# A change to a kernel

A Trainium2 kernel in raw Bass. Each change is traced through the code before it is run; then its result is given, and at the end why.

## The inputs

From the reference program:

~~~python
kernel_name = 'mk_recurrent_d2_jaxref_r8_50f9f7'
~~~

The reference program's inputs, by name, type and shape:

~~~text
L0_attn_x: float32 [8, 256, 256]
L0_attn_W_qkv: float32 [256, 768]
L0_attn_W_o: float32 [256, 256]
L0_ffn_W1: float32 [1024, 256]
L0_ffn_W2: float32 [256, 1024]
L0_ffn_W3: float32 [1024, 256]
L1_attn_wq: float32 [2048, 256]
L1_attn_wk: float32 [2048, 256]
L1_attn_wv: float32 [2048, 256]
L1_attn_wo: float32 [256, 2048]
L1_attn_q_norm_w: float32 [128]
L1_attn_k_norm_w: float32 [128]
L1_attn_rope_cos: float32 [256, 64]
L1_attn_rope_sin: float32 [256, 64]
L1_ffn_gate_w: float32 [16, 256]
L1_ffn_gate_b: float32 [16]
L1_ffn_w1_shared: float32 [256, 176]
L1_ffn_w2_shared: float32 [176, 256]
L1_ffn_w3_shared: float32 [256, 176]
L1_ffn_w1_routed: float32 [16, 256, 176]
L1_ffn_w2_routed: float32 [16, 176, 256]
L1_ffn_w3_routed: float32 [16, 256, 176]
~~~

## The kernel

This version passes the check below. Parts that the changes do not touch are left out, as marked.

~~~python
import concourse.bass as bass
from concourse import mybir
from contextlib import ExitStack
import math
F32 = mybir.dt.float32
F32R = mybir.dt.float32r
I32 = mybir.dt.int32
BF16 = mybir.dt.bfloat16
ALU = mybir.AluOpType
ACT = mybir.ActivationFunctionType
AX = mybir.AxisListType
P = 128
NB, T, D = 8, 256, 256
TT, KD = T // P, D // P
# ... lines 15 to 20 left out
NJ = FF // P
H1, E1 = 16, 128
# ... lines 23 to 30 stand in the diff
GROUP = 4
NG1 = (NTILE + GROUP - 1) // GROUP
# ... lines 33 to 38 stand in the diff
    ctx = ExitStack()
    with ctx:
        def sem(name):
            return ctx.enter_context(nc.semaphore(name))
        def sb(name, shape, dt=F32, stack=ctx):
            return stack.enter_context(nc.sbuf_tensor(name, shape, dt))
        banks = [ctx.enter_context(nc.psum_tensor(f"bank{i}", [P, 512], F32)) for i in range(2)]
        six = ctx.enter_context(nc.psum_tensor("six", [P, 6, 512], F32))
        trio, more = six[:, 0:3, :], six[:, 3:6, :]
        xs_all = sb("x_all", [P, NT, D])
# ... lines 49 to 59 left out
        def region(start, end):
            at = [start]
            def put(name, shape, dt=F32):
                size = math.prod(shape[1:]) * (2 if dt == BF16 else 4)
                t = nc.alloc_sbuf_tensor_at(name, shape, dt, offset=at[0])
                at[0] += (size + 31) // 32 * 32
                assert at[0] <= end, (name, at[0], end)
                return t
            return put
        LOW, XT_END, LATE, TOP = 52224, 52224 + 3 * 16384, 193536, 229344
        ATT_END = 32768
        raw = region(LOW - 16384, LOW)("raw", [P, 2, 2048])
        sa = region(LOW - 16384, LOW)
        had_h, had_l = sa("had_h", [P, NJ // 2, 2 * D], F32R), sa("had_l", [P, NJ // 2, 2 * D], F32R)
        sa = region(LOW, LATE)
        wqk_h, wqk_l = sa("wqk_h", [P, KD, 4 * P], F32R), sa("wqk_l", [P, KD, 4 * P], F32R)
        qkc = sa("qkc", [P, 4, T])
# ... lines 77 to 82 stand in the diff
        w2_a = sa("w2_a", [P, NJ * D])
# ... lines 84 to 88 left out
        xn0 = sa("xn0", [P, 2, TT, D])
# ... lines 90 to 92 left out
        zeros = sa("zeros", [P, 2 * D])
        sa = region(XT_END + ATT_END, LATE)
# ... lines 95 to 113 left out
        gate_bias, before = sa("gate_bias", [P, NE]), sa("before", [P, NE, NE])
# ... lines 115 to 126 left out
        sc = region(LOW, XT_END)
        xT1h, xT1l = sc("xT1h", [P, KD, NB * T], F32R), sc("xT1l", [P, KD, NB * T], F32R)
        g1 = sc("g1", [P, NT, D])
        own_h, own_l = (part[:, :, (NB - 1) * T:NB * T] for part in (xT1h, xT1l))
# ... lines 131 to 144 stand in the diff
        bw = ((bw0_h, bw0_l), (bw1_h, bw1_l))
# ... lines 146 to 155 left out
        sbb = region(LATE + 4 * 4096, TOP)
        yg = sbb("yg", [P, 2, TOPK, D])
# ... lines 158 to 168 stand in the diff
        consts_made, pow_made = sem("consts_made"), sem("pow_made")
        wa_hi, wa_lo = sem("wa_hi"), sem("wa_lo")
        fw_step, fw_lo, fw_done, w2_hi, w2_lo = (sem(n) for n in (
            "fw_step", "fw_lo", "fw_done", "w2_hi", "w2_lo"))
        xT0_ps, qk0_ps, v0_ps, s0_ps, nmaxT_ps, sT0_ps, y0_ps, yT0_ps, o0_ps, up_ps, down_ps = (sem(n) for n in (
            "xT0_ps", "qk0_ps", "v0_ps", "s0_ps", "nmaxT_ps", "sT0_ps", "y0_ps", "yT0_ps", "o0_ps", "up_ps",
            "down_ps"))
        yt0_sb, yq0_ps = sem("yt0_sb"), sem("yq0_ps")
        xT1_ps, lgT_ps, lg_ps, pos_ps = (sem(n) for n in ("xT1_ps", "lgT_ps", "lg_ps", "pos_ps"))
        xT0h_sb, qk_sb, qB_sb, v0_sb, exp0, yT0h_sb, th0_sb, hidh_sb = (sem(n) for n in (
            "xT0h_sb", "qk_sb", "qB_sb", "v0_sb", "exp0", "yT0h_sb", "th0_sb", "hidh_sb"))
        qk_spread = [sem("qk_spread0"), sem("qk_spread1")]
        thf_sb, xT1h_sb, lgT_sb, rth_sb = (sem(n) for n in ("thf_sb", "xT1h_sb", "lgT_sb", "rth_sb"))
        xT1_stored = sem("xT1_stored")
        xT1_loaded = [sem(f"xT1_loaded{b}") for b in range(NB - 1)]
        st0_sb, mv0_sb, ve0_sb, rs0_sb, xn0_sb = (sem(n) for n in ("st0_sb", "mv0_sb", "ve0_sb", "rs0_sb", "xn0_sb"))
        st1_sb, mv1_sb, ve1_sb, rs1_sb, xn1_sb = (sem(n) for n in ("st1_sb", "mv1_sb", "ve1_sb", "rs1_sb", "xn1_sb"))
        xT0l_sb, xT1l_sb, max0, z0_sb, hid_sb, hidl_sb = (sem(n) for n in (
            "xT0l_sb", "xT1l_sb", "max0", "z0_sb", "hid_sb", "hidl_sb"))
        rden0_sb, y0_sb, yT0l_sb, gf_sb, sgf_sb, x1_sb, route, slot_sb = (sem(n) for n in (
            "rden0_sb", "y0_sb", "yT0l_sb", "gf_sb", "sgf_sb", "x1_sb", "route", "slot_sb"))
        cells_cleared, slots_sb = sem("cells_cleared"), sem("slots_sb")
        cells_sent = [sem("cells_sent_even"), sem("cells_sent_odd")]
        qk1_ps, v1_ps, qT1_ps, kT1_ps, s1_ps, y1_ps, yT1_ps, o1_ps = (sem(n) for n in (
            "qk1_ps", "v1_ps", "qT1_ps", "kT1_ps", "s1_ps", "y1_ps", "yT1_ps", "o1_ps"))
        xs_sb, sq_sb, v1_sb, qT1_sb, tanh1, exp1, yT1h_sb, bw_hi = (sem(n) for n in (
            "xs_sb", "sq_sb", "v1_sb", "qT1_sb", "tanh1", "exp1", "yT1h_sb", "bw_hi"))
# ... lines 196 to 205 stand in the diff
        xT_sb, h2_sb, u2_sb, th2_sb, z2_sb, zT_sb, y2_sb = (sem(n) for n in (
            "xT_sb", "h2_sb", "u2_sb", "th2_sb", "z2_sb", "zT_sb", "y2_sb"))
# ... lines 208 to 221 stand in the diff
            eng.wait_ge(s, value)
        A_LOADS = 1
        def raw_ready(eng, n):
            eng.wait_ge(raw_loaded[n % 2], 16 * (n // 2 + 1))
# ... lines 226 to 235 left out
        hadamard, stairs32 = y0[:, 0, 0:P], y0[:, 1, :].rearrange("p (s k) -> p s k", s=2)
        block = ctx.enter_context(nc.Block())
        @block.sync
        def _(sp):
            sp.dma_start(xs_all[:, 0:TT, :], x[0].rearrange("(t p) d -> p t d", p=P)).then_inc(x0_loaded, 16)
            sp.dma_start(ident[:], ident_c).then_inc(ident_loaded, 16)
            sp.dma_start(q_row[:], q_row_c).then_inc(ident_loaded, 16)
            sp.dma_start(wqk_full[:].rearrange("p k c -> p (k c)"), pack_qk).then_inc(qk_loaded, 16)
            sp.dma_start(wvo_full[:], pack_vo).then_inc(vo_loaded, 16)
# ... lines 245 to 247 left out
                      .then_inc(ffn_loaded[n], 16)
# ... lines 249 to 256 stand in the diff
                for h in range(GH):
# ... lines 258 to 261 left out
            sp.wait_ge(consts_loaded, 16 * N_CONST)
# ... lines 263 to 275 left out
            def clear_cells(b):
                sp.wait_ge(pow_made, 5)
                after(sp, cells_cleared, 16 * b)
                sp.dma_start(rows_dram.rearrange("(e c p q) d -> c p e (q d)", e=NE + 1, c=NB, p=P)[b],
                             zeros[:].unsqueeze(1).to_broadcast([P, NE + 1, 2 * D])).then_inc(cells_cleared, 16)
            clear_cells(0)
            sp.wait_ge(fw_lo, 1)
            sp.dma_start(xs_all[:, NT // 2:NT, :],
# ... lines 284 to 291 stand in the diff
                sp.wait_ge(xT1l_sb, b + 1)
                for s, part in enumerate((xT1h_c, xT1l_c)):
                    sp.dma_start(xT1_dram[s, b],
                                 part[:].bitcast(F32).rearrange("p k t -> p (k t)")).then_inc(xT1_stored, 16)
# ... lines 296 to 306 stand in the diff
            sp.wait_ge(up_ps, NJ * last)
            for part in qk_spread:
                sp.wait_ge(part, 16 * GH * NB)
            sp.wait_ge(xT1_stored, 32 * (last - 1))
            for b in range(last - 1):
                load_norm(b, 0)
# ... lines 313 to 338 stand in the diff
                return nc.values_load_multi_w_load_instructions(
# ... lines 340 to 347 stand in the diff
                load_rows(j, j, c[j])
            for g in range(1, NG1 + 2):
                first = max(0, GROUP * (g - 2))
                c = cells(first, min(NTILE, GROUP * (g + 1)) - first)
# ... lines 352 to 359 stand in the diff
                    sp.wait_ge(bw_hi, 4 * (2 * w + n + 1))
                    sp.wait_ge(bw_lo, 4 * (2 * w + n + 1))
                    half = (A_LOADS + n) % 2
                    sp.dma_start(raw[:, half, :], pack_attn[bass.ds(2 * w + n + 2, 1)].rearrange("a p n -> p (a n)"))\
                      .then_inc(raw_loaded[half], 16)
# ... lines 365 to 370 left out
        def _(pe):
# ... lines 372 to 676 left out
            pe.wait_ge(ident_loaded, 32)
# ... lines 678 to 693 left out
            def shared_up(m):
# ... lines 695 to 698 left out
                w = [v[:].rearrange("p (k c) -> p k c", k=KD) for v in (sh_h, sh_l)]
# ... lines 700 to 704 left out
            def rows_T(i, j):
                pe.wait_ge(xg_loaded[j], 16 * (i // GROUP + 1))
                after(pe, xTl_sb, i - 1)
                for k in range(KD):
                    last = pe.transpose(six[:, j % 2, k * P:(k + 1) * P], xg[:, j, k * P:(k + 1) * P], ident[:])
                last.then_inc(xg_ps, 1)
# ... lines 711 to 722 stand in the diff
            def hidden_T(m, r):
                pe.wait_ge(z2_sb, m + 1)
                after(pe, zT_sb, m - 1)
# ... lines 726 to 741 stand in the diff
                    logits_T(t, six[:, 1, :], (own_h, own_l))
# ... lines 743 to 750 left out
                    tables_T(six[:, 0, :])
# ... lines 752 to 758 stand in the diff
                    hidden_T(m - 1, (m - 1) % 2)
            pe.wait_ge(tables_made, 1)
            expert_of = experts_of_tiles(mybir.EngineType.PE)
            pe.wait_ge(rth_sb, NB)
# ... lines 763 to 775 stand in the diff
            hidden_T(m - 1, (m - 1) % 2)
            expert_down(m - 1, (m - 1) % 2, expert_of(NTILE - 1))
# ... lines 778 to 858 left out
            def unit_pair(w, first):
                for i in range(2 * NB):
# ... lines 861 to 863 left out
                    after(pe, v1_sb, n)
# ... lines 865 to 871 stand in the diff
                            pe.wait_ge(yT1l_sb, n - 2)
# ... lines 873 to 876 left out
                    if not first or i >= 2:
                        mix1(n - 2, i - 2)
                    pe.wait_ge(xs_sb, 2 * n + 2)
                    if not first or i >= 3:
                        project_o(n - 3, i - 3)
                    if not first or i >= 1:
# ... lines 883 to 905 left out
        def _(act):
            def qk_hi(n):
                act.wait_ge(qk_loaded, 16)
                act.activation(qk_half(wqk_h, n), qk_half(wqk_full, n), ACT.Copy).then_inc(wa_hi, 1)
            def vo_hi():
                act.wait_ge(vo_loaded, 16)
                act.activation(wvo_h[:], wvo_full[:], ACT.Copy).then_inc(wa_hi, 1)
            def norm_T0(b):
                act.wait_ge(xT0_ps, b + 1)
                act.activation(xT0h[b % 2][:].rearrange("p k t -> p (k t)"), norm_bank(b), ACT.Copy).then_inc(xT0h_sb, 1)
            def query_key(b, s):
# ... lines 917 to 919 left out
                act.activation(qkc[:, 2 * s:2 * s + 2, :].rearrange("p n t -> p (n t)"), qk_bank(b, s),
                               ACT.Copy, scale=1.0 if s else float(E0) ** -0.5).then_inc(qk_sb, 1)
# ... lines 922 to 927 left out
            def heads_T(b, g):
                act.wait_ge(y0_ps, 4 * b + g + 1)
                after(act, yq0_ps, 4 * b + g - 1)
                act.activation(yt0[:, g % 2, :], six[:, 4, 0:T], ACT.Copy).then_inc(yt0_sb, 1)
            def out_T(b):
                act.wait_ge(yT0_ps, b + 1)
                act.activation(yT0h[:].rearrange("p k t -> p (k t)"), banks[0][:, :], ACT.Copy).then_inc(yT0h_sb, 1)
# ... lines 935 to 939 left out
            def hidden_hi(b, j):
                act.wait_ge(hid_sb, 8 * b + j + 1)
                after(act, down_ps, 8 * b + j - 3)
                act.activation(hid_h[:, j % 4, :], hid[:, j % 2, :], ACT.Copy).then_inc(hidh_sb, 1)
# ... lines 944 to 947 left out
            def norm_T1(b, bank):
# ... lines 949 to 951 left out
                act.activation(xT1h_c[:].rearrange("p k t -> p (k t)"), bank, ACT.Copy).then_inc(xT1h_sb, 1)
            def norm_T1_last(b, bank):
                act.wait_ge(xT1_ps, b + 1)
                act.activation(own_h, bank.rearrange("p (k t) -> p k t", k=KD), ACT.Copy).then_inc(xT1h_sb, 1)
            def logits_T(b, bank):
                act.wait_ge(lgT_ps, b + 1)
                act.activation(lgT[:], bank[:, 0:T], ACT.Copy).then_inc(lgT_sb, 1)
# ... lines 959 to 962 left out
            def ffn_hi(w, full, n):
                act.wait_ge(ffn_loaded[n], 32)
                act.activation(ffn_half(w, n), ffn_half(full, n), ACT.Copy).then_inc(wa_hi, 1)
            def hadamard_hi():
                act.wait_ge(fw_step, 2)
                act.activation(had_h[:].rearrange("p j d -> p (j d)"),
                               xs_all[:, NT // 2:NT, :].rearrange("p t d -> p (t d)"), ACT.Copy).then_inc(w2_hi, 1)
            def down_hi(i):
                act.wait_ge(fw_done, i + 1)
                act.activation(w2_h[:, 2 * i:2 * i + 2, :].rearrange("p j d -> p (j d)"), HAD_BANK[i],
                               ACT.Copy, scale=0.25 * float(FF) ** -0.5).then_inc(w2_hi, 1)
            def values(b, par, bank=banks[1][:, :]):
                act.wait_ge(v0_ps, b + 1)
# ... lines 976 to 981 stand in the diff
                hidden_hi(0, 0)
# ... lines 983 to 1012 left out
            def batch(b, par, final):
# ... lines 1014 to 1017 left out
                gate_out(t)
# ... lines 1019 to 1027 stand in the diff
                hidden_hi(b, 0)
                exps(b, 1)
# ... lines 1030 to 1072 left out
            def shared_tanh(m):
# ... lines 1074 to 1076 left out
                act.activation(th2[:, r, :], o[:, 0:HE], ACT.Tanh, scale=0.5).then_inc(th2_sb, 1)
            def shared_hidden_T(m, r):
                act.wait_ge(z2_ps, m + 1)
                after(act, down2_ps, m - 1)
                act.activation(zT[:, r, :, :].rearrange("p c t -> p (c t)"), six[:, 2 + r, 0:2 * P], ACT.Copy)\
                   .then_inc(zT_sb, 1)
            def expert_linear(m, r):
                act.wait_ge(up2_ps, m + 1)
                act.wait_ge(z2_sb, m - 1)
                act.activation(h2[:, r, :], banks[r][:, HE:2 * HE], ACT.Copy).then_inc(h2_sb, 1)
            def expert_tanh(m, r):
                act.wait_ge(u2_sb, m + 1)
                act.activation(th2[:, r, :], banks[r][:, 0:HE], ACT.Tanh, scale=0.5).then_inc(th2_sb, 1)
            def rows_T(i, r):
                act.wait_ge(xg_ps, i + 1)
                after(act, up2_ps, NS + i - 1)
                act.activation(xTh[:, r, :, :].rearrange("p k t -> p (k t)"), six[:, r, 0:KD * P], ACT.Copy).then_inc(xT_sb, 1)
# ... lines 1094 to 1102 stand in the diff
                    act.wait_ge(raw_loaded[raw_half], (v - par) * 8 + 16 * ((A_LOADS + par) // 2 + 1))
                    after(act, o1_ps, NB * (v - 1))
                c = slice(512 * q, 512 * q + 512)
                act.activation(bw[par][0][:, c], raw[:, raw_half, c], ACT.Copy).then_inc(bw_hi, 1)
            for m in range(NS):
                if m == 3:
                    logits_T(t, six[:, 1, :])
                if m == NS - 2:
                    act.wait_ge(tables_made, 1)
                    expert_of = experts_of_tiles(mybir.EngineType.Activation)
# ... lines 1113 to 1117 left out
                if m >= 2:
# ... lines 1119 to 1125 stand in the diff
            rows_T(0, 0)
            rows_T(1, 1)
            for i in range(NTILE):
                m = NS + i
                expert_linear(m, m % 2)
                if i < NTILE - 2:
                    up_parts(i + 2, i % 2)
                    rows_T(i + 2, i % 2)
# ... lines 1134 to 1141 stand in the diff
                act.wait_ge(rstd_sb, n + 1)
# ... lines 1143 to 1153 left out
            def step(n, i, first, last_unit, next_unit, final):
                def live(lag):
                    return not first or i >= lag
                for tt in range(TT):
# ... lines 1158 to 1160 left out
                    act.activation(xs[:, i % 2, tt, :, :, :].rearrange("p s h e -> p (s h e)"), banks[tt][:, :],
                                   ACT.Copy).then_inc(xs_sb, 1)
                act.wait_ge(v1_ps, n + 1)
                if first and i == 0:
                    act.wait_ge(pow_made, N_POW + 7)
                act.activation(v1[:, i % 4, :, :, 0:E1], banks[0][:, :].rearrange("p (t h e) -> p t h e", t=TT, h=2),
                               ACT.Copy).then_inc(v1_sb, 1)
# ... lines 1168 to 1209 left out
        def _(dve):
# ... lines 1211 to 1216 left out
            def lo(out, full, hi):
                return dve.tensor_tensor(out=out, in0=full, in1=f32(hi), op=ALU.subtract)
# ... lines 1219 to 1311 left out
            def router(b, part, bank=banks[1]):
# ... lines 1313 to 1354 left out
                if part == 6:
# ... lines 1356 to 1358 left out
                    dve.tensor_copy(slots_all[:, bass.ds(TT * b, TT), :], r_slot4[:]).then_inc(slots_sb, 1)
            def qk_lo(n):
                dve.wait_ge(wa_hi, n + 1)
                lo(qk_half(wqk_l, n), qk_half(wqk_full, n), qk_half(wqk_h, n)).then_inc(wa_lo, 1)
            def vo_lo():
                dve.wait_ge(wa_hi, 3)
                lo(wvo_l[:], wvo_full[:], wvo_h[:]).then_inc(wa_lo, 1)
            def ffn_lo(count, wl, full, wh, n):
                dve.wait_ge(wa_hi, count)
                lo(ffn_half(wl, n), ffn_half(full, n), ffn_half(wh, n)).then_inc(wa_lo, 1)
            def hadamard_lo():
                dve.wait_ge(w2_hi, 1)
                lo(had_l[:].rearrange("p j d -> p (j d)"), xs_all[:, NT // 2:NT, :].rearrange("p t d -> p (t d)"),
                   had_h[:].rearrange("p j d -> p (j d)")).then_inc(fw_lo, 1)
            def down_lo(i):
                dve.wait_ge(w2_hi, i + 2)
                c = slice(2 * i, 2 * i + 2)
                dve.scalar_tensor_tensor(out=w2_l[:, c, :].rearrange("p j d -> p (j d)"), in0=HAD_BANK[i],
                                         scalar=0.25 * float(FF) ** -0.5,
# ... lines 1378 to 1384 stand in the diff
                dve.wait_ge(x_loaded, 16 * N_X)
                dve.tensor_tensor(out=strict_b[:], in0=tri_mul[:], in1=ident[:], op=ALU.subtract)
# ... lines 1387 to 1425 left out
            def batch(b, final):
# ... lines 1427 to 1455 left out
                    stats(b + 2, st0, mv0, ve0, st0_sb, mv0_sb, ve0_sb)
# ... lines 1457 to 1464 stand in the diff
                heads_out(b, 2)
# ... lines 1466 to 1492 left out
            dve.wait_ge(consts_loaded, 16 * N_CONST)
# ... lines 1494 to 1498 left out
            dve.wait_ge(later_loaded, 16 * N_LATER)
# ... lines 1500 to 1503 left out
            def unit_lo(v, par, q):
# ... lines 1505 to 1507 left out
                lo(bw[par][1][:, c], raw[:, half, c], bw[par][0][:, c]).then_inc(bw_lo, 1)
# ... lines 1509 to 1532 left out
            def tables_row(bank):
                dve.wait_ge(tile_rows, 1)
                dve.tensor_copy(tile_row[0:1, :], bank[0:1, 0:NG1 * GROUP + NG1 * GROUP // PACK]).then_inc(tables_made, 1)
            def shared_hidden(m):
                r = m % 2
                dve.wait_ge(th2_sb, m + 1)
                dve.scalar_tensor_tensor(out=u2[:, r, :], in0=th2[:, r, :], scalar=1.0, in1=banks[r][:, 0:HE],
                                         op0=ALU.add, op1=ALU.mult).then_inc(u2_sb, 1)
            def shared_product(m):
# ... lines 1542 to 1544 left out
                dve.tensor_tensor(out=z2[:, r, 0:HE], in0=u2[:, r, :], in1=banks[r][:, HE:2 * HE], op=ALU.mult)\
                   .then_inc(z2_sb, 1)
# ... lines 1547 to 1561 stand in the diff
            def expert_silu(m, r):
                dve.wait_ge(th2_sb, m + 1)
                dve.wait_ge(u2_sb, m + 1)
                dve.wait_ge(z2_ps, m - 1)
                dve.scalar_tensor_tensor(out=z2[:, r, 0:HE], in0=th2[:, r, :], scalar=1.0, in1=banks[r][:, 0:HE],
                                         op0=ALU.add, op1=ALU.mult).then_inc(z2_sb, 1)
            dve.memset(z2[:, :, HE:2 * P], 0.0)
            for m in range(NS):
# ... lines 1570 to 1598 left out
            rows_lo(1, 1)
# ... lines 1600 to 1616 stand in the diff
                dve.tensor_tensor(out=sq[:, tt, :], in0=x_qk, in1=x_qk, op=ALU.mult).then_inc(sq_sb, 1)
# ... lines 1618 to 1624 left out
            def key_T(n, i, unit):
                dve.wait_ge(kT1_ps, n + 1)
                dve.tensor_tensor(out=kT1[:, i % 2, :, :], in0=more[:, 2, :].rearrange("p (h t) -> p h t", h=2),
                                  in1=qk_scale[:, bass.ds(2 * unit, 2)].unsqueeze(2).to_broadcast([P, 2, T]),
# ... lines 1629 to 1696 left out
            dve.wait_ge(pow_made, N_POW + 6)
# ... lines 1698 to 1715 left out
        def _(pool):
# ... lines 1717 to 1724 left out
            pool.wait_ge(pow_made, 4)
# ... lines 1726 to 1732 stand in the diff
            def residual(b):
                pool.wait_ge(sgf_sb, b + 1)
                xb = xs_all[:, bass.ds(2 * b, TT), :]
                pool.tensor_tensor(out=xb, in0=gate0[:], in1=xb, op=ALU.add).then_inc(x1_sb, 1)
            def hidden_lo(b, j):
# ... lines 1738 to 1743 stand in the diff
                for n in range(first, first + count):
                    tt, k = n // TOPK, n % TOPK
                    pool.indirect_dma_start(
                        out=rows_dram,
                        out_offset=bass.IndirectOffsetOnAxis(ap=slots_all[:, TT * b + tt, k:k + 1], axis=0),
                        in_=(xn1_even, xn1_odd)[b % 2][:, tt, :], in_offset=None, bounds_check=CELLS * P - 1,
                        oob_is_err=False).then_inc(cells_sent[b % 2], 16)
            def batch(b, first, final):
# ... lines 1752 to 1758 stand in the diff
                hidden_lo(b, 2)
                if first:
# ... lines 1761 to 1777 left out
            pool.wait_ge(later_loaded, 16 * N_LATER)
# ... lines 1779 to 1781 left out
            pool.wait_ge(pow_made, N_POW + 2)
            pool.tensor_tensor(out=cosT_sb[:], in0=cosT_sb[:], in1=sinT_sb[:], op=ALU.add).then_inc(pow_made, 1)
            pool.wait_ge(pow_made, N_POW + 3)
            pool.tensor_tensor(out=cosT_sb[:], in0=cosT_sb[:], in1=col[0], op=ALU.mult).then_inc(pow_made, 1)
            pool.wait_ge(pow_made, N_POW + 4)
            pool.tensor_tensor(out=cosT_sb[:], in0=cosT_sb[:], in1=col[1], op=ALU.mult).then_inc(pow_made, 1)
            pool.wait_ge(pow_made, N_POW + 5)
            pool.tensor_scalar(out=qk_scale[:], in0=cosT_sb[:], scalar1=float(E1) ** -0.5 / CAP, scalar2=0.0,
                               op0=ALU.mult, op1=ALU.add).then_inc(pow_made, 1)
            pool.wait_ge(pow_made, N_POW + 6)
# ... lines 1792 to 1817 left out
            def unit_pair(w, first):
                for i in range(2 * NB):
# ... lines 1820 to 1823 left out
                    if n == 0:
                        for j in range(GROUP):
                            pool.wait_ge(y2_stored[j], 16 * ((NTILE - 1 - j) // GROUP + 1))
                    if n < 2 * NT:
                        fetch_rows(n)
            def fetch_rows(u):
                v = u // 2
                after(pool, g1_sb, TOPK * (v - 1))
                for k in range(u % 2 * 2, u % 2 * 2 + 2):
                    pool.indirect_dma_start(
                        out=yg[:, v % 2, k, :], out_offset=None, in_=rows_dram,
# ... lines 1835 to 1843 stand in the diff
                up_parts(i, i % 2)
            pool.wait_ge(down2_ps, NS + NTILE)
# ... lines 1846 to 1850 left out
def _layouts(x, W_qkv, W_o, W1, W2, W3, wq, wk, wv, wo, gate_w, w1s, w2s, w3s, w1r, w2r, w3r):
# ... lines 1852 to 1871 left out
    return dict(pack_qk=qk, pack_vo=np.concatenate(vo, 1),
                pack_w1=chunks(np.ascontiguousarray(W1.T)).reshape(P, -1),
                pack_w3=chunks(np.ascontiguousarray(W3.T)).reshape(P, -1),
                pack_w2=chunks(np.ascontiguousarray(W2.T)).reshape(P, -1),
                pack_attn=np.stack(attn), pack_shared=expert(w1s, w3s, w2s),
                pack_experts=np.stack([expert(w1r[e], w3r[e], w2r[e]) for e in range(NE)]))
# ... lines 1878 to 1880 left out
def _constants():
# ... lines 1882 to 1884 left out
    hadamard = np.array([[1.0]])
    while hadamard.shape[0] < P:
        hadamard = np.block([[hadamard, hadamard], [hadamard, -hadamard]])
# ... lines 1888 to 1897 left out
    before = np.broadcast_to((np.arange(NE)[None, :] < np.arange(NE)[:, None]), (P, NE, NE))
# ... lines 1899 to 1925 left out
~~~

## The check

Each version is built for the chip and then run in the instruction-level simulator with its race detector on. The run must end, and the outputs must be finite and agree with the reference within bounds. A version can fail by a data race, a semaphore race, a deadlock, NaN or inf, wrong values, a read of memory that it has not written, or a refusal by the build. The simulator fills memory that was never written with NaN and refuses most reads of bytes that still belong to an earlier tile. The race detector takes semaphore waits and drains, with what follows from them, as order. Queue order serves between TensorE's matmuls and transposes, except in the row-tile case below; on another engine it does not order a compute instruction's write after an earlier compute instruction's read, whatever the distance. It also counts as data races, when nothing orders them, two engines on one PSUM bank and 32-partition quadrant, reads included; two matmuls from different row tiles of one tiling mode into one bank and quadrant; and two Pool instructions in which different Q7 cores both read or both write the same 16 partitions, the cores being counted from each operand's start partition. A wait on an engine's compute instruction covers its earlier compute instructions. Most reads of SBUF or PSUM bytes last written under another tensor's name are refused, padding included.

## Change 1, to the kernel above

~~~diff
--- before.py
+++ after.py
@@ -23,8 +23,8 @@
 NU = H1 // 2
 CAP = 50.0
 NE, TOPK, HE = 16, 4, 176
-UW = KD * 2 * HE
-EW = UW + 2 * D
+UW, DW = KD * 2 * HE, 2 * D
+EW = UW + DW
 NS = NT
 CELLS = (NE + 1) * NT
 NTILE = TOPK * NT + NE - 1
@@ -33,6 +33,7 @@
 PACK = 4
 ROUTE = 18
 UNIT0 = NTILE - 7
+STAGED = (4, 4, 4, 4)
 LN_EPS, RMS_EPS = 1e-5, 1e-6
 def build(nc, x, pack_qk, pack_vo, pack_w1, pack_w3, pack_w2, pack_attn, pack_experts, pack_shared, gate_b, q_norm, k_norm,
           rope_cosT, rope_sinT, ident_c, hadamard_c, stairs_c, tri_mul_c, q_row_c, k_rows_c, before_c, route_c, out):
@@ -77,6 +78,9 @@
         xT0h_even, xT0l_even = sa("xT0h_even", [P, KD, T], F32R), sa("xT0l_even", [P, KD, T], F32R)
         w1_h, w1_l = sa("w1_h", [P, KD, FF], F32R), sa("w1_l", [P, KD, FF], F32R)
         w3_h, w3_l = sa("w3_h", [P, KD, FF], F32R), sa("w3_l", [P, KD, FF], F32R)
+        stage_full = region(XT_END, LATE)("stage_full", [P, 4, DW])
+        stage_l = region(XT_END, LATE)("stage_l", [P, 4, DW], F32R)
+        stage_h = region(LOW - 4 * DW * 4, LOW)("stage_h", [P, 4, DW], F32R)
         wqk_full = region(LOW + 4096, LATE)("wqk_full", [P, KD, 4 * P])
         w1_full, w3_full = (region(LOW + at, LATE)(name, [P, KD, FF]) for name, at in (
             ("w1_full", 3 * 8192), ("w3_full", 5 * 8192)))
@@ -131,14 +135,19 @@
         sc = region(XT_END, LATE)
         sh_h, sh_l = sc("sh_h", [P, KD * 2 * HE], F32R), sc("sh_l", [P, KD * 2 * HE], F32R)
         up_h = region(XT_END, LATE)("up_h", [P, 2, UW], F32R)
-        experts = sc("experts", [P, NE, EW])
-        h2, u2, th2 = sc("h2", [P, 2, HE]), sc("u2", [P, 2, HE]), sc("th2", [P, 2, HE])
-        z2, zT = sc("z2", [P, 2, 2 * P]), sc("zT", [P, 2, 2, P])
+        ex_up, ex_dn = sc("ex_up", [P, NE, UW]), sc("ex_dn", [P, NE, DW], F32R)
+        th2, z2 = sc("th2", [P, 2, HE]), sc("z2", [P, 2, 2 * P])
+        zT = sc("zT", [P, 2, 2, P])
+        zTh = region(XT_END + 4 * (2 * UW + NE * EW + 2 * HE + 4 * P), LATE)("zTh", [P, 2, 2, P], F32R)
+        u2 = region(XT_END + 4 * (2 * UW + NE * EW + 2 * HE + 8 * P), LATE)("u2", [P, 2, HE])
+        h2, zTl_even = sc("h2", [P, 2, HE]), sc("zTl_even", [P, 2, P], F32R)
         sc = region(LATE, TOP)
         bw0_h, bw0_l = sc("bw0_h", [P, 2048], F32R), sc("bw0_l", [P, 2048], F32R)
         xg, y2 = sc("xg", [P, GROUP, D]), sc("y2", [P, GROUP, D])
         xTh, xTl = sc("xTh", [P, 2, KD, P], F32R), sc("xTl", [P, 2, KD, P], F32R)
         up_l = sc("up_l", [P, 2, UW], F32R)
+        zTl = (zTl_even, sc("zTl_odd", [P, 2, P], F32R))
+        dn_l = [region(LOW - 16384 + 4 * c, LOW)(f"dn_l{n}", [P, DW], F32R) for n, c in enumerate((0, EW, UW))]
         sbb = region(XT_END, LATE)
         s_acc = sbb("s_acc", [P, NT, D])
         bw1_h, bw1_l = sbb("bw1_h", [P, 2048], F32R), sbb("bw1_l", [P, 2048], F32R)
@@ -158,11 +167,12 @@
         th_g = sbb("th_g", [P, TT * D])
         cells_dram = nc.dram_tensor("cells_scratch", [CELLS, P, D], F32).ap()
         rows_dram = cells_dram.rearrange("c p d -> (c p) d")
+        dn_dram = nc.dram_tensor("dn_scratch", [2, NE, P, DW], F32).ap()
         xT1_dram = nc.dram_tensor("xT1_scratch", [2, NB, P, KD * T], F32).ap()
         x0_loaded, x_loaded, later_loaded, consts_loaded = (sem(n) for n in (
             "x0_loaded", "x_loaded", "later_loaded", "consts_loaded"))
-        ident_loaded, qk_loaded, vo_loaded, w2_loaded = (sem(n) for n in (
-            "ident_loaded", "qk_loaded", "vo_loaded", "w2_loaded"))
+        ident_loaded, qk_loaded, vo_loaded, stage_loaded = (sem(n) for n in (
+            "ident_loaded", "qk_loaded", "vo_loaded", "stage_loaded"))
         ffn_loaded = [sem("ffn_half0_loaded"), sem("ffn_half1_loaded")]
         raw_loaded = [sem("raw_loaded0"), sem("raw_loaded1")]
         out_stored = sem("out_stored")
@@ -196,10 +206,12 @@
         ssq_sb, msq_sb, rstd_sb, qn_sb, masked1 = (sem(n) for n in ("ssq_sb", "msq_sb", "rstd_sb", "qn_sb", "masked1"))
         kT1_sb, rden1_sb, y1_sb, yT1l_sb, acc1, bw_lo = (sem(n) for n in (
             "kT1_sb", "rden1_sb", "y1_sb", "yT1l_sb", "acc1", "bw_lo"))
-        sh_hi, sh_lo, tile_rows, tables_made, experts_loaded = (sem(n) for n in (
-            "sh_hi", "sh_lo", "tile_rows", "tables_made", "experts_loaded"))
+        ex_hi, ex_lo, tile_rows, tables_made, experts_loaded = (sem(n) for n in (
+            "ex_hi", "ex_lo", "tile_rows", "tables_made", "experts_loaded"))
         TABLE_STEPS = 12
-        xTl_sb, up_hi, up_lo, yr_sb = sem("xTl_sb"), sem("up_hi"), sem("up_lo"), sem("yr_sb")
+        xTl_sb, zTh_sb = sem("xTl_sb"), sem("zTh_sb")
+        dn_made, dn_stored = sem("dn_made"), sem("dn_stored")
+        dn_loaded = [sem(f"dn_loaded{n}") for n in range(3)]
         xg_loaded = [sem(f"xg_loaded{j}") for j in range(GROUP)]
         y2_stored = [sem(f"y2_stored{j}") for j in range(GROUP)]
         xg_ps, up2_ps, z2_ps, down2_ps = (sem(n) for n in ("xg_ps", "up2_ps", "z2_ps", "down2_ps"))
@@ -208,14 +220,18 @@
         yg_loaded = [sem(f"yg_loaded{n}") for n in range(4)]
         g1_sb, thg_sb, gate_sb, so_sb, o_sb_made = (sem(n) for n in (
             "g1_sb", "thg_sb", "gate_sb", "so_sb", "o_sb_made"))
-        N_CONST, N_W2, N_X, N_LATER, N_POW = 2, 2, 4, 6, 5
+        N_CONST, N_W2, N_X, N_LATER, N_POW, N_EXPERT = 2, 2, 4, 6, 5, 6
         def experts_of_tiles(engine):
             packed = nc.values_load_multi_w_load_instructions(
                 tile_pack[0:1, :], engines=[engine], min_val=0, max_val=NE ** PACK - 1,
                 skip_runtime_bounds_check_because="four numbers of experts, each under sixteen, as base-16 digits")[1]
             return lambda i: (packed[i // PACK] >> (4 * (i % PACK))) & (NE - 1)
-        def weights(e, first, count):
-            return experts[:, bass.ds(e, 1), first:first + count].rearrange("p a n -> p (a n)")
+        def weights(w, e, first, count):
+            return w[:, bass.ds(e, 1), first:first + count].rearrange("p a n -> p (a n)")
+        def staged(r):
+            return range(sum(STAGED[:r]), sum(STAGED[:r + 1]))
+        def parts_made(r):
+            return r + sum(STAGED[:r])
         def after(eng, s, value):
             if isinstance(value, int) and value <= 0:
                 return
@@ -249,8 +265,8 @@
             load_ffn(0)
             sp.dma_start(stairs32, stairs_c).then_inc(consts_loaded, 16)
             sp.dma_start(kA.rearrange("p g t -> p (g t)"), k_rows_c).then_inc(consts_loaded, 16)
-            sp.dma_start(hadamard[:], hadamard_c).then_inc(w2_loaded, 16)
-            sp.dma_start(w2_a[:], pack_w2).then_inc(w2_loaded, 16)
+            sp.dma_start(hadamard[:], hadamard_c).then_inc(stage_loaded, 16)
+            sp.dma_start(w2_a[:], pack_w2).then_inc(stage_loaded, 16)
             def spread(b, u):
                 sp.wait_ge(qk_sb, 2 * b + 2)
                 after(sp, sT0_ps, 4 * (b - 1) + 2 * u + 2)
@@ -284,8 +300,19 @@
                          x[NB // 2:NB].rearrange("b (t p) d -> p (b t) d", p=P)).then_inc(later_loaded, 16)
             sp.wait_ge(fw_done, 4)
             sp.dma_start(raw[:, 0, 0:EW], pack_shared).then_inc(raw_loaded[0], 16)
-            sp.dma_start(raw[:, 1, :], pack_attn[0]).then_inc(raw_loaded[1], 16)
+            def load_down(r):
+                e = staged(r)
+                sp.dma_start(stage_full[:], pack_experts[e[0]:e[-1] + 1, :, UW:EW].rearrange("e p n -> p e n"))\
+                  .then_inc(stage_loaded, 16)
+            def store_down(r):
+                e = staged(r)
+                sp.wait_ge(dn_made, parts_made(r + 1))
+                for s, part in enumerate((stage_h, stage_l)):
+                    sp.dma_start(dn_dram[s, e[0]:e[-1] + 1].rearrange("e p n -> p e n"),
+                                 part[:].bitcast(F32)).then_inc(dn_stored, 16)
+                sp.wait_ge(dn_stored, 32 * (r + 1))
             spread(1, 0)
+            load_down(0)
             clear_cells(1)
             spread(1, 1)
             def store_norm(b):
@@ -296,11 +323,20 @@
             def load_norm(b, s):
                 sp.dma_start((xT1h, xT1l)[s][:, :, b * T:(b + 1) * T].bitcast(F32),
                              xT1_dram[s, b].rearrange("p (k t) -> p k t", k=KD)).then_inc(xT1_loaded[b], 16)
-            def load_expert(e):
-                sp.dma_start(experts[:, e, :], pack_experts[e]).then_inc(experts_loaded, 16)
+            def load_experts(first, end):
+                sp.dma_start(ex_up[:, first:end, :], pack_experts[first:end, :, 0:UW].rearrange("e p n -> p e n"))\
+                  .then_inc(experts_loaded, 16)
+                sp.dma_start(ex_dn[:, first:end, :].bitcast(F32), dn_dram[0, first:end].rearrange("e p n -> p e n"))\
+                  .then_inc(experts_loaded, 16)
             last = NB - 1
             for b in range(1, last):
                 spread(b + 1, 0)
+                if b <= len(STAGED):
+                    store_down(b - 1)
+                if b < len(STAGED):
+                    load_down(b)
+                if b == len(STAGED):
+                    sp.dma_start(raw[:, 1, :], pack_attn[0]).then_inc(raw_loaded[1], 16)
                 store_norm(b - 1)
                 clear_cells(b + 1)
                 spread(b + 1, 1)
@@ -313,26 +349,23 @@
             store_norm(last - 1)
             sp.wait_ge(sT0_ps, NG * NB)
             sp.wait_ge(cells_cleared, 16 * NB)
-            for e in range(5):
-                load_expert(e)
+            load_experts(0, 5)
             sp.wait_ge(xT1_stored, 32 * last)
             load_norm(last - 1, 0)
             sp.wait_ge(y0_ps, NG * NB)
             sp.wait_ge(up_ps, NJ * NB)
             for b in range(last):
                 load_norm(b, 1)
-            for e in range(5, 10):
-                load_expert(e)
+            load_experts(5, 10)
             sp.wait_ge(yT0_ps, NB)
             sp.wait_ge(down_ps, NJ * NB)
-            for e in range(10, NE):
-                load_expert(e)
+            load_experts(10, NE)
             def load_rows(i, j, cell):
                 after(sp, xg_ps, i - GROUP + 1)
                 sp.dma_start(xg[:, j, :], cells_dram[bass.ds(cell, 1)].rearrange("a p d -> p (a d)"))\
                   .then_inc(xg_loaded[j], 16)
             def store_rows(i, j, cell):
-                sp.wait_ge(yr_sb, i + 1)
+                sp.wait_ge(y2_sb, NS + i + 1)
                 sp.dma_start(cells_dram[bass.ds(cell, 1)].rearrange("a p d -> p (a d)"), y2[:, j, :])\
                   .then_inc(y2_stored[j], 16)
             def cells(first, count):
@@ -340,8 +373,18 @@
                     tile_cell[0:1, first:first + count] if isinstance(first, int) else tile_cell[0:1, bass.ds(first, count)],
                     engines=[mybir.EngineType.SP], min_val=0, max_val=CELLS - 1,
                     skip_runtime_bounds_check_because="a tile lies in its expert's rows or in the spare ones")[1]
+            def load_down_l(i):
+                if i < 2:
+                    sp.wait_ge(ex_lo, 1)
+                else:
+                    sp.wait_ge(down2_ps, NS + i - 2)
+                sp.dma_start(dn_l[i % 3][:].bitcast(F32), dn_dram[1, bass.ds(expert_of(i), 1)].rearrange("a p n -> p (a n)"))\
+                  .then_inc(dn_loaded[i % 3], 16)
             sp.wait_ge(tables_made, 1)
+            expert_of = experts_of_tiles(mybir.EngineType.SP)
             c = cells(0, GROUP)
+            load_down_l(0)
+            load_down_l(1)
             for sent in cells_sent:
                 sp.wait_ge(sent, 16 * TT * TOPK * NB // 2)
             for j in range(GROUP):
@@ -352,8 +395,11 @@
                 for i in range(GROUP * g, GROUP * (g + 1)):
                     if i < NTILE:
                         load_rows(i, i % GROUP, c[i - first])
-                    if 0 <= i - 7 < NTILE:
-                        store_rows(i - 7, (i - 7) % GROUP, c[i - 7 - first])
+                    if 2 <= i - 5 < NTILE:
+                        load_down_l(i - 5)
+                    if 0 <= i - 8 < NTILE:
+                        store_rows(i - 8, (i - 8) % GROUP, c[i - 8 - first])
+            sp.wait_ge(down2_ps, NS + NTILE)
             sp.dma_start(raw[:, 0, :], pack_attn[1]).then_inc(raw_loaded[0], 16)
             with sp.Fori(0, NU // 2 - 1) as w:
                 for n in range(2):
@@ -711,12 +757,12 @@
             def expert_up(m, i, r):
                 pe.wait_ge(z2_sb, m - 1)
                 pe.wait_ge(xTl_sb, i + 1)
-                pe.wait_ge(up_hi, i + 1)
+                pe.wait_ge(ex_hi, i + 2)
                 o, c = banks[r][:, 0:2 * HE], [slice(k * 2 * HE, (k + 1) * 2 * HE) for k in range(KD)]
                 for k in range(KD):
                     pe.matmul(o, xTh[:, r, k, :], up_h[:, r, c[k]], start=k == 0, stop=False)
                     pe.matmul(o, xTl[:, r, k, :], up_h[:, r, c[k]], start=False, stop=False)
-                pe.wait_ge(up_lo, i + 1)
+                pe.wait_ge(ex_lo, i + 2)
                 for k in range(KD):
                     last = pe.matmul(o, xTh[:, r, k, :], up_l[:, r, c[k]], start=False, stop=k == KD - 1)
                 last.then_inc(up2_ps, 1)
@@ -726,16 +772,26 @@
                 for c in range(2):
                     last = pe.transpose(six[:, 2 + r, c * P:(c + 1) * P], z2[:, r, c * P:(c + 1) * P], ident[:])
                 last.then_inc(z2_ps, 1)
-            def expert_down(m, r, e=None):
+            def shared_down(m, r):
                 pe.wait_ge(zT_sb, m + 1)
-                after(pe, y2_sb, min(m - 1, NS))
-                after(pe, yr_sb, m - 1 - NS)
+                after(pe, y2_sb, m - 1)
                 for c in range(2):
-                    first = UW + c * D
-                    w = raw[:, 0, first:first + D] if e is None else weights(e, first, D)
-                    last = pe.matmul(six[:, 4 + r, 0:D], zT[:, r, c, :], w, start=c == 0, stop=c == 1)
+                    last = pe.matmul(six[:, 4 + r, 0:D], zT[:, r, c, :], raw[:, 0, UW + c * D:UW + (c + 1) * D],
+                                     start=c == 0, stop=c == 1)
                 last.then_inc(down2_ps, 1)
-            pe.wait_ge(sh_lo, 1)
+            def expert_down(m, r, e):
+                i = m - NS
+                pe.wait_ge(zT_sb, m + 1)
+                pe.wait_ge(y2_sb, m - 1)
+                pe.wait_ge(dn_loaded[i % 3], 16 * (i // 3 + 1))
+                o = six[:, 4 + r, 0:D]
+                for c in range(2):
+                    w = weights(ex_dn, e, c * D, D)
+                    pe.matmul(o, zTh[:, r, c, :], w, start=c == 0, stop=False)
+                    pe.matmul(o, zTl[r][:, c, :], w, start=False, stop=False)
+                    last = pe.matmul(o, zTh[:, r, c, :], dn_l[i % 3][:, c * D:(c + 1) * D], start=False, stop=c == 1)
+                last.then_inc(down2_ps, 1)
+            pe.wait_ge(ex_lo, 1)
             for m in range(NS):
                 if m == 3:
                     pe.wait_ge(slot_sb, NB)
@@ -752,7 +808,7 @@
                 if m == 3:
                     pe.wait_ge(gf_sb, NB)
                 if m >= 2:
-                    expert_down(m - 2, m % 2)
+                    shared_down(m - 2, m % 2)
                 if m == 2:
                     pe.wait_ge(sgf_sb, NB)
                 if m >= 1:
@@ -763,13 +819,16 @@
             rows_T(0, 0)
             rows_T(1, 1)
             pe.wait_ge(slot_sb, NB + 1)
-            pe.wait_ge(experts_loaded, 16 * NE)
+            pe.wait_ge(experts_loaded, 16 * N_EXPERT)
             for i in range(NTILE):
                 m = NS + i
                 expert_up(m, i, i % 2)
                 if i < NTILE - 2:
                     rows_T(i + 2, (i + 2) % GROUP)
-                expert_down(m - 2, m % 2, expert_of(i - 2) if i >= 2 else None)
+                if i < 2:
+                    shared_down(m - 2, m % 2)
+                else:
+                    expert_down(m - 2, m % 2, expert_of(i - 2))
                 hidden_T(m - 1, (m - 1) % 2)
             m = NS + NTILE
             expert_down(m - 2, m % 2, expert_of(NTILE - 2))
@@ -865,7 +924,7 @@
                     project_qk(n, i, 0)
                     after(pe, acc1, n - 3)
                     if first and i == 1:
-                        pe.wait_ge(yr_sb, NTILE)
+                        pe.wait_ge(y2_sb, NS + NTILE)
                     project_qk(n, i, 1)
                     if not first or i >= 1:
                         if not first or i >= 3:
@@ -976,6 +1035,9 @@
                 after(act, y0_ps, 4 * b)
                 act.activation(v0[:, par, :, :, 0:E0], bank.rearrange("p (t h e) -> p t h e", t=TT, h=H0),
                                ACT.Copy).then_inc(v0_sb, 1)
+            def dn_hi(r):
+                act.wait_ge(stage_loaded, 16 * (N_W2 + r + 1))
+                act.activation(stage_h[:], stage_full[:], ACT.Copy).then_inc(dn_made, 1)
             def first_batch():
                 gate_tanh(0, 0)
                 gate_tanh(0, 1)
@@ -1019,9 +1081,12 @@
                 out_T(t)
                 exps(b, 0)
                 values(b, par)
+                if b <= len(STAGED):
+                    dn_hi(b - 1)
                 if final:
                     raw_ready(act, 0)
-                    act.activation(sh_h[:], raw[:, 0, 0:KD * 2 * HE], ACT.Copy).then_inc(sh_hi, 1)
+                    act.wait_ge(dn_stored, 32 * len(STAGED))
+                    act.activation(sh_h[:], raw[:, 0, 0:KD * 2 * HE], ACT.Copy).then_inc(ex_hi, 1)
                 heads_T(b, 0)
                 gate_tanh(b, 0)
                 gate_tanh(b, 1)
@@ -1094,9 +1159,12 @@
             def rows_out(m, r, out):
                 act.wait_ge(down2_ps, m + 1)
                 act.activation(out, six[:, 4 + r, 0:D], ACT.Copy).then_inc(y2_sb, 1)
+            def expert_out(i, j):
+                after(act, y2_stored[j], 16 * (i // GROUP))
+                rows_out(NS + i, j % 2, y2[:, j, :])
             def up_parts(i, r):
                 after(act, up2_ps, NS + i - 1)
-                act.activation(up_h[:, r, :], weights(expert_of(i), 0, UW), ACT.Copy).then_inc(up_hi, 1)
+                act.activation(up_h[:, r, :], weights(ex_up, expert_of(i), 0, UW), ACT.Copy).then_inc(ex_hi, 1)
             def unit_hi(v, par, q):
                 raw_half = (A_LOADS + par) % 2
                 if q == 0:
@@ -1119,7 +1187,7 @@
                     rows_out(m - 2, m % 2, g1[:, m - 2, :])
                 if m >= 1:
                     shared_hidden_T(m - 1, (m - 1) % 2)
-            act.wait_ge(experts_loaded, 16 * NE)
+            act.wait_ge(experts_loaded, 16 * N_EXPERT)
             act.wait_ge(up2_ps, NS)
             up_parts(0, 0)
             up_parts(1, 1)
@@ -1134,8 +1202,12 @@
                 expert_tanh(m, m % 2)
                 if i < 2:
                     rows_out(m - 2, i, g1[:, m - 2, :])
+                else:
+                    expert_out(i - 2, (i - 2) % GROUP)
                 if 0 <= i - UNIT0 < 4:
                     unit_hi(0, 0, i - UNIT0)
+            for i in (NTILE - 2, NTILE - 1):
+                expert_out(i, i % GROUP)
             def scores_exp(n, i):
                 r = i % 2
                 act.wait_ge(s1_ps, n + 1)
@@ -1378,7 +1450,7 @@
                                          in1=f32(w2_h[:, c, :]).rearrange("p j d -> p (j d)"),
                                          op0=ALU.mult, op1=ALU.subtract).then_inc(w2_lo, 1)
             def hadamard_consts():
-                dve.wait_ge(w2_loaded, 16 * N_W2)
+                dve.wait_ge(stage_loaded, 16 * N_W2)
                 dve.tensor_copy(hadamard_r[:], hadamard[:])
                 dve.tensor_scalar(out=hadamard_n[:], in0=hadamard[:], scalar1=-1.0, scalar2=None, op0=ALU.mult)
             def router_consts():
@@ -1457,8 +1529,8 @@
                 norm_T1(t, banks[0][:, :])
                 hidden(b, 3)
                 if final:
-                    dve.wait_ge(sh_hi, 1)
-                    lo(sh_l[:], raw[:, 0, 0:KD * 2 * HE], sh_h[:]).then_inc(sh_lo, 1)
+                    dve.wait_ge(ex_hi, 1)
+                    lo(sh_l[:], raw[:, 0, 0:KD * 2 * HE], sh_h[:]).then_inc(ex_lo, 1)
                 maxima(b, 3)
                 queries_max(b, 3)
                 hidden(b, 4)
@@ -1547,15 +1619,17 @@
             def hidden_T(m, r):
                 dve.wait_ge(z2_ps, m + 1)
                 after(dve, down2_ps, m - 1)
-                dve.tensor_copy(zT[:, r, :, :].rearrange("p c t -> p (c t)"), six[:, 2 + r, 0:2 * P]).then_inc(zT_sb, 1)
+                if m < NS:
+                    dve.tensor_copy(zT[:, r, :, :].rearrange("p c t -> p (c t)"), six[:, 2 + r, 0:2 * P]).then_inc(zT_sb, 1)
+                else:
+                    zh = zTh[:, r, :, :].rearrange("p c t -> p (c t)")
+                    dve.tensor_copy(zh, six[:, 2 + r, 0:2 * P]).then_inc(zTh_sb, 1)
+                    dve.wait_ge(zTh_sb, m - NS + 1)
+                    lo(zTl[r][:].rearrange("p c t -> p (c t)"), six[:, 2 + r, 0:2 * P], zh).then_inc(zT_sb, 1)
             def rows_lo(i, r):
                 dve.wait_ge(xT_sb, i + 1)
                 lo(xTl[:, r, :, :].rearrange("p k t -> p (k t)"), six[:, r, 0:KD * P],
                    xTh[:, r, :, :].rearrange("p k t -> p (k t)")).then_inc(xTl_sb, 1)
-            def expert_out(i, j):
-                dve.wait_ge(down2_ps, NS + i + 1)
-                after(dve, y2_stored[j], 16 * (i // GROUP))
-                dve.tensor_copy(y2[:, j, :], six[:, 4 + i % 2, 0:D]).then_inc(yr_sb, 1)
             def expert_hidden(m, r):
                 dve.wait_ge(h2_sb, m - NS + 1)
                 dve.tensor_tensor(out=banks[r][:, 0:HE], in0=banks[r][:, 0:HE], in1=h2[:, r, :], op=ALU.mult).then_inc(u2_sb, 1)
@@ -1600,17 +1674,13 @@
             for i in range(NTILE):
                 m = NS + i
                 expert_hidden(m, m % 2)
-                if i >= 2:
-                    expert_out(i - 2, (i - 2) % GROUP)
                 hidden_T(m - 1, (m - 1) % 2)
+                expert_silu(m, m % 2)
                 if i < NTILE - 2:
                     rows_lo(i + 2, i % 2)
-                expert_silu(m, m % 2)
                 if 0 <= i - UNIT0 < 4:
                     unit_lo(0, 0, i - UNIT0)
             hidden_T(NS + NTILE - 1, (NS + NTILE - 1) % 2)
-            for i in (NTILE - 2, NTILE - 1):
-                expert_out(i, i % GROUP)
             def squares(n, i, tt):
                 dve.wait_ge(xs_sb, 2 * n + tt + 1)
                 x_qk = xs[:, i % 2, tt, :, :, :].rearrange("p s h e -> p (s h e)")
@@ -1726,7 +1796,7 @@
             inverse_root(0, ve0, rs0, ve0_sb, rs0_sb)
             w2_b = xs_all[:, NT // 2:NT, :].rearrange("p t d -> p (t d)")
             pairs_in, pairs_out = (v.rearrange("p (g two c) -> p g two c", two=2, c=D) for v in (w2_a[:], w2_b))
-            pool.wait_ge(w2_loaded, 16 * N_W2)
+            pool.wait_ge(stage_loaded, 16 * N_W2)
             for n, op in enumerate((ALU.add, ALU.subtract)):
                 pool.tensor_tensor(out=pairs_out[:, :, n, :], in0=pairs_in[:, :, 0, :], in1=pairs_in[:, :, 1, :], op=op)\
                     .then_inc(fw_step, 1)
@@ -1738,6 +1808,12 @@
                 pool.wait_ge(hidh_sb, 8 * b + j + 1)
                 pool.tensor_tensor(out=hid_l[:, j % 4, :], in0=hid[:, j % 2, :], in1=hid_h[:, j % 4, :].bitcast(F32),
                                    op=ALU.subtract).then_inc(hidl_sb, 1)
+            def dn_lo(r, parts):
+                if r < len(STAGED):
+                    pool.wait_ge(dn_made, parts_made(r) + 1)
+                    for n in parts:
+                        pool.tensor_tensor(out=stage_l[:, n, :], in0=stage_full[:, n, :],
+                                           in1=stage_h[:, n, :].bitcast(F32), op=ALU.subtract).then_inc(dn_made, 1)
             def send_rows(b, first, count):
                 pool.wait_ge(cells_cleared, 16 * b + 16)
                 pool.wait_ge(slots_sb, b + 1)
@@ -1752,7 +1828,10 @@
                 t = b - 1
                 if not first:
                     residual(t)
+                    dn_lo(b - 1, (0, 1))
                 hidden_lo(b, 0)
+                if not first:
+                    dn_lo(b - 1, (2, 3))
                 hidden_lo(b, 1)
                 if not first:
                     inverse_root(t, ve1, rs1, ve1_sb, rs1_sb)
@@ -1835,9 +1914,9 @@
                         in_offset=bass.IndirectOffsetOnAxis(ap=slots_all[:, v, k:k + 1], axis=0),
                         bounds_check=CELLS * P - 1, oob_is_err=False).then_inc(yg_loaded[u % 4], 16)
             def up_parts(i, r):
-                pool.wait_ge(up_hi, i + 1)
-                pool.tensor_tensor(out=up_l[:, r, :], in0=weights(expert_of(i), 0, UW), in1=up_h[:, r, :].bitcast(F32),
-                                   op=ALU.subtract).then_inc(up_lo, 1)
+                pool.wait_ge(ex_hi, i + 2)
+                pool.tensor_tensor(out=up_l[:, r, :], in0=weights(ex_up, expert_of(i), 0, UW), in1=up_h[:, r, :].bitcast(F32),
+                                   op=ALU.subtract).then_inc(ex_lo, 1)
             pool.wait_ge(tables_made, 1)
             expert_of = experts_of_tiles(mybir.EngineType.Pool)
             for i in range(NTILE):
~~~

### Trace

1. Hunks in order.
- Sizes: UW = 704, DW = 512, EW = 1216; STAGED = (4,4,4,4).
- New views `stage_full`/`stage_l` at XT_END and `stage_h` at LOW-8192.
- `experts` splits into `ex_up` and `ex_dn`; `zTh`, `u2`, `zTl`, `dn_l` are new or moved.
- `dn_scratch` in DRAM; `stage_loaded` replaces `w2_loaded`; `ex_hi`/`ex_lo` replace four semaphores; `zTh_sb`, `dn_made`, `dn_stored`, `dn_loaded` are added.
- SP: `load_down`, `store_down`, later `raw[:,1]` load, `load_experts`, `load_down_l`, stores at lag 8.
- PE: `shared_down`, and `expert_down` with three products.
- ACT: `dn_hi`, `expert_out`. DVE: `hidden_T` splits hi/lo, `expert_out` removed. Pool: `dn_lo`.

2. Space after XT_END = 101376, limit LATE, 92160 bytes. sh_h and sh_l end at 5632, ex_up at 50688, ex_dn at 83456, th2 at 84864, z2 at 86912, zT at 88960, h2 at 90368, zTl_even at 91392. It fits. In the LATE region: 16384 + 8192 + 4096 + 5632 = 34304, plus 1024 for zTl_odd = 35328, under 35808.

3. Do the aliases hold? zTh starts at 4*(1408+19456+352+512) = 86912, which is zT. `hidden_T(16)` waits `down2_ps` 15, so shared_down(14), the last reader of zT[0], has finished; m = 17 waits 16. u2 sits at 88960, on h2. `expert_linear(16)` waits `z2_sb` 15, so product 14 has read u2[0]; m = 17 waits 16. Both hold.

4. Staging. `dn_hi(0)` waits stage_loaded 48 and makes dn_made 1. Pool waits 1 and makes 2 to 5; SP waits `parts_made(1)` = 5, stores, waits dn_stored 32, then issues load_down(1). Round 3: ACT makes 16, Pool 17 to 20, SP waits 20. stage_l lies on stage_full, but each Pool subtraction is the same element in and out, after ACT has read all of it. stage_h lies on raw[:,1]; `pack_attn[0]` is now loaded at b = 4 after dn_stored 128. sh_h lies on stage_l, and ACT waits `dn_stored, 32 * len(STAGED)`. The earlier load_down(0) follows fw_done 4.

5. Could SP block a producer? At b = 1, store_down(0) needs Pool's parts (2,3), placed after hidden_lo(1,0), and that needs hidden_hi(1,0). spread(1,1) and clear_cells(1) were issued already, so no cycle appears. b = 4 is the same shape.

6. `dn_l`: floats 0, 1216 and 704 of raw. Slots 0 and 1 wait ex_lo 1, after both reads of raw's up part; slot 2 lies on the shared down weights and waits down2_ps 16, when all sixteen shared_down are finished. Load 3 waits 17, so expert_down 0 has finished. Load 78 waits 92, so expert 75 has. PE waits 16*(i//3+1). The load of pack_attn[1] follows down2_ps 95. Nothing is left open there.

7. `ex_lo` has DVE for its first increment and Pool for the rest. Pool waits ex_hi 2, ACT issues that after up2_ps 16, and PE reached it through ex_lo 1: ordered. `ex_hi` is ACT alone.

8. y2: expert_out(i) waits 16*(i//4) on y2_stored[j], so tile i-4 is stored. That store is issued at SP position i+4, behind xg_ps i+1 and down2_ps 16+i-3, both earlier than tile i's output. The last load_down_l is at position 83, the last store at 86; positions run to 87. `first = 4(g-2)` makes c[i-8-first] start at 0.

9. Operands: `lo(zTl...)` has one PSUM input and one SBUF input, legal on VectorE. zTh_sb m-15 orders the read after the write, which the Trainium skill (VectorE: DVE Perf Modes) requires, since the DRAIN does not make it safe.

10. Now the bytes of the expert loads. Before the change, expert e occupied 5632 + 4864e. Experts 0 to 4 covered 5632..29952, under ATT_END = 32768, after sT0_ps and cells_cleared. Experts 5 to 9 covered 29952..54272, after `y0_ps` and `up_ps`. Experts 10 to 15 covered 54272..83456, after `yT0_ps` and `down_ps`.
After it, `load_experts(0, 5)` keeps the first position, but writes two ranges: ex_up[0:5] at 5632..19712, and ex_dn[0:5] at 50688 + 0..10240 = 50688..60928.

11. Is anything still alive in 50688..60928 at that point? That is 17920..28160 into `sa = region(XT_END + ATT_END, LATE)`, the attention-phase allocator, whose names (lines 95 to 113) are left out. Until now, SP held those bytes until y0_ps and up_ps were full below 54272, and until yT0_ps and down_ps were full above. The new DMA is issued after only `sp.wait_ge(sT0_ps, NG * NB)` and the clears. sT0_ps full says the last score transposes are finished, and PE's work before them; it says nothing of the last batch's value mixing, output projection, up or down matmuls that PE issues after them. Tensors for those (such as w2_h, w2_l, hid_h and hid_l) are of a kind that must lie somewhere in this memory. ex_dn[5:10] at 60928..71168 likewise now precedes yT0_ps and down_ps.
No printed line adds an order from the final readers to this DMA. A DMA queue waits for nothing but what SP waited for. The exact tenants are unseen, so certainty is not available.

12. Would it be something else first? An overwritten weight would also give wrong values, but unordered accesses are reported as a race. The staging handshake, aliases and tail close on printed lines. The weakest place is `load_experts(0, 5)`: its ex_dn half moved 50 KB up while its waits stayed at the old position. The forecast is a data race between this DMA and last-batch attention or FFN operands, with a pass possible if those bytes happen to be dead by then.

Verdict before the run: it fails with a data race (chance of passing: 35 in 100).

### Result

The version failed with a data race.

~~~text
RaceCondition: Single-core race (core 0)
WRITE(ex_dn_147) without proper synchronization with prior op READ(w2_h_89) which is PE instruction #3582, but this WRITE is only synchronized with PE instructions through #3565. The current op is SDMA packets on HWDGE queue of SP (qSPDynamicHW) engines 0,1,2,3,4,5,6,7,8,9,10,11,12,13,14,15 (#130 on engine 0).
Prior Instruction I-6883 :  PE Matmult out=[dt.float32@six_set+2816:[[3072, 128], [1, 256]]] in=[dt.float32r@w2_h_89_set+768:[[2048, 128], [1, 256]], dt.float32r@hid_l_97_set+896:[[1024, 128], [1, 128]]] start_tensor_calc=False stop_tensor_calc=False tile_size=(128, 128) tile_position=(0, 0) 
Current Instruction I-388 :  SP DMACopy out=[dt.float32@ex_dn_147_set:[[8192, 128], [512, 5], [1, 512]]] in=[dt.float32@dn_scratch_set:[[512, 128], [65536, 5], [1, 512]]] queue=qSPDynamicHW mode=Copy oob_is_err=True cce_op=AluOpType.bypass single_packet=False ant_dge_precooked=True  update:S[experts_loaded]+=16
~~~

## Trying a fix

Steps 10 to 12 found it: the DMA writing `ex_dn_147`, five experts by 512 floats, is `load_experts(0, 5)`; PE #3582 reads `w2_h_89`, and SP covers PE only through #3565. All of `ex_dn` needs the `yT0_ps` and `down_ps` waits; `ex_up` may keep its places.

~~~diff
--- before.py
+++ after.py
@@ -221,5 +221,5 @@
         g1_sb, thg_sb, gate_sb, so_sb, o_sb_made = (sem(n) for n in (
             "g1_sb", "thg_sb", "gate_sb", "so_sb", "o_sb_made"))
-        N_CONST, N_W2, N_X, N_LATER, N_POW, N_EXPERT = 2, 2, 4, 6, 5, 6
+        N_CONST, N_W2, N_X, N_LATER, N_POW, N_EXPERT = 2, 2, 4, 6, 5, 4
         def experts_of_tiles(engine):
             packed = nc.values_load_multi_w_load_instructions(
@@ -327,6 +327,4 @@
                 sp.dma_start(ex_up[:, first:end, :], pack_experts[first:end, :, 0:UW].rearrange("e p n -> p e n"))\
                   .then_inc(experts_loaded, 16)
-                sp.dma_start(ex_dn[:, first:end, :].bitcast(F32), dn_dram[0, first:end].rearrange("e p n -> p e n"))\
-                  .then_inc(experts_loaded, 16)
             last = NB - 1
             for b in range(1, last):
@@ -361,4 +359,5 @@
             sp.wait_ge(down_ps, NJ * NB)
             load_experts(10, NE)
+            sp.dma_start(ex_dn[:].bitcast(F32), dn_dram[0].rearrange("e p n -> p e n")).then_inc(experts_loaded, 16)
             def load_rows(i, j, cell):
                 after(sp, xg_ps, i - GROUP + 1)
~~~

`ex_dn`, bytes 50688 to 83456 after XT_END, is now written only behind the waits that held experts 10 to 15 before the change. `ex_up` ends at 50688, within the ranges its three places allowed. Four DMAs give 64, which `16 * N_EXPERT` matches. The risk is a second fault the first one hid: `z2` and `th2` moved onto bytes whose earlier tenants are left out, and the expert phase has not been shown to run. A pass is more likely than not. Chance of passing: 70 in 100.

The patched version passed the check.

The run confirms that the patched version passes; it was not run on a chip. The patch cures the fault: the waits come before the load. It gives up the overlap of `ex_dn[:, 0:10]` with the last batch's work that `yT0_ps` and `down_ps` count, which, apart from expert 0's half, was not allowed by the old waits. "All of `ex_dn` needs" both waits is too strong: bytes 50688 to 54272 formerly followed `y0_ps` and `up_ps`, so expert 0's half could load there. `N_EXPERT` was not tested alone.

## Why change 1 failed

The deciding rule, from the check: a write needs order after earlier reads of its bytes, and semaphore waits and drains, with what follows from them, count as order; against PE's reads this DMA had only what SP had waited for. Before the change, bytes above 54272 were loaded after `sp.wait_ge(down_ps, NJ * NB)`. The Trainium skill (Trainium Architecture — The Big Picture) calls unsynced access to the same memory a real hazard, so a chip could multiply by overwritten weights; not run.

The trace in hindsight. The forecast was right. Steps 10 and 11 decided it by comparing each byte range with the waits that used to precede its load. Step 11 named `w2_h` among possible tenants by inference, since its placement is left out; the message settles that. Its "after only" is too strong: SP had also passed earlier waits, such as `sp.wait_ge(up_ps, NJ * last)`, and a wait on PE covers PE's earlier instructions. The message puts that cover at #3565, short of the read at #3582.

Step 12 is false in "moved 50 KB up": expert 0's down part went from 5632 + 2816 = 8448 to 50688, 42240 bytes, and expert 4's from 27904 to 58880, 30976 bytes.

Step 11's second exposure, `ex_dn[5:10]` ahead of `yT0_ps` and `down_ps`, is absent from the patched version, where the one `ex_dn` load follows both. No run isolates it.

To carry over. When a buffer loaded in stages into memory being freed is split or moved, recompute the byte range of every staged load and match each with the waits that free those bytes.
